# A change to a kernel

A Trainium2 kernel in Tile for eight cores. Each change is traced through the code before it is run; then its result is given, and at the end why.

## The inputs

From the reference program:

~~~python
kernel_name = 'mk_pixart_seq_d1_seqx_r8_355142'
~~~

The reference program's inputs, by name, type and shape, before any split over the cores:

~~~text
x: bfloat16 [32, 128, 128]
cond_1024: bfloat16 [32, 128]
ctx_1024: bfloat16 [32, 77, 128]
L0_xcond_W_mod: bfloat16 [128, 768]
L0_xcond_b_mod: bfloat16 [768]
L0_xcond_W_qkv: bfloat16 [128, 384]
L0_xcond_b_qkv: bfloat16 [384]
L0_xcond_W_proj: bfloat16 [128, 128]
L0_xcond_b_proj: bfloat16 [128]
L0_xcond_W_qc: bfloat16 [128, 128]
L0_xcond_b_qc: bfloat16 [128]
L0_xcond_W_kvc: bfloat16 [128, 256]
L0_xcond_b_kvc: bfloat16 [256]
L0_xcond_W_cproj: bfloat16 [128, 128]
L0_xcond_b_cproj: bfloat16 [128]
L0_xcond_W_mlp1: bfloat16 [128, 512]
L0_xcond_b_mlp1: bfloat16 [512]
L0_xcond_W_mlp2: bfloat16 [512, 128]
L0_xcond_b_mlp2: bfloat16 [128]
~~~

## The kernel

This version passes the check below. Parts that the changes do not touch are left out, as marked.

~~~python
import numpy as np
import ml_dtypes
from concourse import mybir
from concourse.replica_groups import get_dma_mask_from_physical, logical_to_physical_core_id, CoreAddress
BF = mybir.dt.bfloat16
F32 = mybir.dt.float32
I32 = mybir.dt.int32
ALU = mybir.AluOpType
ACT = mybir.ActivationFunctionType
AX = mybir.AxisListType
ET = mybir.EngineType
B, N, H, S, NH, HD, MLP = 4, 128, 128, 77, 16, 8, 512
G = J = 4
EPS = 1e-6
SCALE = HD ** -0.5
LIM = (80.0 / SCALE) ** 2
LIM_QK = LIM ** 0.5
LIM_QC, LIM_KC = 512.0, 100.0
assert LIM_QC * LIM_KC <= LIM * 1.0001
BETA2 = 16.0
def input_shard_spec():
    s = ("core_a", "core_b", "hbm")
    return {"x": (s, None, None), "cond_1024": (s, None), "ctx_1024": (s, None, None)}
LAT = {"pe": 200, "act": 200, "dve": 150, "pool": 90, "dma": 0}
UNITS = {"s": 2, "m": 4}
# ... lines 26 to 28 left out
    def __init__(self, kind):
        self.uses, self.phys, self.kind, self.first = 0, None, kind, None
class Plan:
    def __init__(self):
        self.ops, self.wr, self.rd, self.given = [], {}, {}, {}
    def bank(self, kind="m"):
        return Bank(kind)
    def input(self, key, t):
        self.given[key] = t
    def add(self, alts, fn, r=(), w=(), banks=(), tail=0, name=""):
        o = Op()
        o.alts, o.fn, o.banks, o.tail, o.name = alts, fn, list(banks), tail, name
        o.deps, o.succ, o.fresh, o.t0 = set(), [], [], 0
        for b in o.banks:
            if b.uses == 0:
                o.fresh.append(b)
                b.first = o
            else:
                o.deps.add(b.first)
            b.uses += 1
        for k in r:
            if k in self.wr:
                o.deps |= set(self.wr[k])
            else:
                o.t0 = max(o.t0, self.given[k])
            self.rd.setdefault(k, []).append(o)
        for k in w:
            o.deps |= set(self.rd.get(k, [])) | set(self.wr.get(k, []))
            self.wr[k], self.rd[k] = [o], []
        o.deps.discard(o)
        for d in o.deps:
            d.succ.append(o)
        self.ops.append(o)
        return o
    def solve(self, window, act_cost, spread):
        for o in reversed(self.ops):
            e, c = min(o.alts, key=lambda a: a[1])
            o.rank = c + max([s.rank + LAT[e] for s in o.succ] + [o.tail * spread])
        free = {"pe": 0.0, "act": 0.0, "dve": 0.0, "pool": 0.0}
        unit_free = {k: [0.0] * n for k, n in UNITS.items()}
        in_use = {k: [False] * n for k, n in UNITS.items()}
        uses, left, order = {}, {o: len(o.deps) for o in self.ops}, []
        ready = [o for o in self.ops if not o.deps]
        while ready:
# ... lines 73 to 110 left out
            for n in o.succ:
                left[n] -= 1
                if left[n] == 0:
                    ready.append(n)
        assert len(order) == len(self.ops)
        order.sort(key=lambda o: o.start)
        return max(o.end for o in order), order
    def best(self):
        tries = [(w, a, s) for w in (0, 40, 100, 200) for a in (-100, 0, 100, 200) for s in (0, 500, 1000, 1500, 2000, 3000)]
        t = min(tries, key=lambda t: self.solve(*t)[0])
        return self.solve(*t)[1]
class Direct:
    def __init__(self, run, units):
        self.run, self.units, self.n = run, units, {k: 0 for k in units}
    def bank(self, kind="m"):
        b = Bank(kind)
        b.phys = self.units[kind][self.n[kind] % len(self.units[kind])]
        self.n[kind] += 1
        return b
    def add(self, alts, fn, r=(), w=(), banks=(), tail=0, name=""):
        self.run(alts[0][0], fn, banks)
def kernel(tc, ins, outs):
    nc = tc.nc
    W = {k[len("L0_xcond_"):]: v for k, v in ins.items() if k.startswith("L0_xcond_")}
    cst_dram = nc.inline_tensor(np.eye(128, dtype=np.float32).astype(ml_dtypes.bfloat16), name="cst_table")
    hb_dram = nc.inline_tensor(np.kron(np.eye(NH), np.ones((HD, HD))).astype(ml_dtypes.bfloat16), name="head_table")
    with (
        tc.sbuf_pool(name="w", bufs=1) as wp,
        tc.psum_pool(name="ps", bufs=1) as ps,
    ):
        gath = wp.tile([128, 8, 4 * H], BF, name="gath")
        with tc.collective(replica_groups=[list(range(8))], shared_outs=[gath[:]], sems=B) as cc:
            body(tc, nc, outs[0], ins, W, cst_dram, hb_dram, wp, ps, gath, cc)
def dve_c(n, k=65):
    return n / 0.96 + k
def act_c(n, k=51):
    return n / 1.2 + k
def body(tc, nc, out, ins, W, cst_dram, hb_dram, wp, ps, gath, cc):
    pe, dve, act, pool = nc.tensor, nc.vector, nc.scalar, nc.gpsimd
    act.preload_act_table_set("natural_log_exp_and_others")
    E = {"pe": pe, "dve": dve, "act": act, "pool": pool}
    unit_tiles = {"s": [ps.tile([128, 1024], F32, name=f"pair{i}") for i in range(UNITS["s"])],
                  "m": [ps.tile([128, 512], F32, name=f"bank{i}") for i in range(UNITS["m"])]}
    def tl(shape, dt, name):
        return wp.tile(shape, dt, name=name)
    def mm(o, l, r, start=True, stop=True):
        pe.matmul(o, lhsT=l, rhs=r, start=start, stop=stop, skip_group_check=True)
    x = tl([128, B, H], BF, "x")
    cnd = tl([B, H], BF, "cnd")
    ctx = tl([S, B, H], BF, "ctx")
    cst = tl([128, 128], BF, "cst")
    hb = tl([128, 128], BF, "hb")
    wmod = tl([128, 6 * H], BF, "wmod")
    wqkv = tl([128, 3 * H], BF, "wqkv")
    wkvc = tl([128, 2 * H], BF, "wkvc")
    wproj = tl([128, H], BF, "wproj")
    wqc = tl([128, H], BF, "wqc")
    wcp = tl([128, H], BF, "wcp")
    w1 = tl([128, MLP], BF, "w1")
    w2 = tl([128, 4, H], BF, "w2")
    brow = {}
    e0 = tl([128, 128], BF, "e0")
# ... lines 173 to 175 left out
        brow[k] = tl([128, n], BF, k)
# ... lines 177 to 184 left out
    okt = tl([128, B + 1], F32, "okt")
# ... lines 186 to 188 left out
    dve.memset(mhalf[:], -0.5)
    def bsl(k, a=0, n=128):
        return brow[k][:, a:a + n]
    def bias_load(eng, k):
        eng.dma_start(out=brow[k][0:1, :], in_=W[k][:].unsqueeze(0))
    xs = [ins["x"][b].rearrange("(p q) h -> q p h", q=4) for b in range(B)]
    nc.sync.dma_start(out=x[:, 0], in_=xs[0])
    act.dma_start(out=cnd[:], in_=ins["cond_1024"][:, :])
    nc.sync.dma_start(out=wmod[:], in_=W["W_mod"][:, :])
    act.dma_start(out=cst[:], in_=cst_dram[:, :])
    nc.sync.dma_start(out=x[:, 1], in_=xs[1])
    act.dma_start(out=wqkv[:], in_=W["W_qkv"][:, :])
    nc.sync.dma_start(out=x[:, 2], in_=xs[2])
    act.dma_start(out=x[:, 3], in_=xs[3])
    nc.sync.dma_start(out=hb[:], in_=hb_dram[:, :])
    nc.sync.dma_start(out=ctx[:], in_=ins["ctx_1024"].rearrange("b s h -> s b h"))
    nc.sync.dma_start(out=wkvc[:], in_=W["W_kvc"][:, :])
    nc.sync.dma_start(out=wproj[:], in_=W["W_proj"][:, :])
    bias_load(pool, "b_mod")
    bias_load(pool, "b_qkv")
    nc.sync.dma_start(out=wqc[:], in_=W["W_qc"][:, :])
# ... lines 210 to 215 left out
    bias_load(nc.sync, "b_mlp2")
    nc.sync.dma_start(out=w1[:], in_=W["W_mlp1"][:, :])
    bias_load(nc.sync, "b_mlp1")
    ident = cst[:, :]
    wkm_t = tl([128, J * 136], BF, "wkm")
    wkcm_t = tl([128, J * 136], BF, "wkcm")
    vp = tl([128, B, NH, HD + 1], BF, "vp")
    vcp = tl([S, B, NH, HD + 1], BF, "vcp")
    rows = tl([128, 2 * B + 1, H], BF, "rows")
    pool.memset(wkm_t[:], 0.0)
    pool.memset(wkcm_t[:], 0.0)
    pool.memset(vp[:], 1.0)
    pool.memset(vcp[:], 1.0)
    pool.memset(rows[:], 0.0)
    wkm = wkm_t[:, 0:512].rearrange("p (j c) -> p j c", j=J)
    wkcm = wkcm_t[:, 0:512].rearrange("p (j c) -> p j c", j=J)
    def masked_fill(t, src):
        dst = t[:].rearrange("p (j r) -> p j r", j=J)[:, :, 0:128].rearrange("p j (g r) -> p j g r", g=G)[:, :, :, 0:HD]
        return lambda e, _: E[e].tensor_copy(dst, src.rearrange("p (g j d) -> p j g d", g=G, j=J))
    ex = tl([128, B], F32, "ex")
    cT = tl([128, B], BF, "cT")
    cTr = tl([128, B, 128], BF, "cTr")
    mod = tl([128, 4, B], F32, "mod")
    xh = tl([128, B, H], BF, "xh")
    xnT = tl([128, B, N], BF, "xnT")
    qT = tl([128, B, N], BF, "qT")
    km = tl([128, B, J, N], BF, "km")
    ch = tl([S, B, H], BF, "ch")
    ctxT = tl([128, B, S], BF, "ctxT")
    kcm = tl([128, J, B, S], BF, "kcm")
    gates = tl([128, 2, B, H], BF, "gates")
    wpg = tl([128, B, H], BF, "wpg")
    w2g = tl([128, B, 4, H], BF, "w2g")
    vbs = tl([128, 2], BF, "vbs")
    pt = tl([128, 2, B, G, J * 128], BF, "pt")
    rec = tl([128, 2, B, NH], F32, "rec")
    on = tl([128, 2, B, NH, HD], BF, "on")
    oT = tl([128, 2, B, N], BF, "oT")
    x1 = tl([128, B, H], F32, "x1")
    x2 = tl([128, B, H], F32, "x2")
    xh2 = tl([128, 2, B, H], BF, "xh2")
    xt2 = tl([128, B, N], BF, "xt2")
    qc = tl([128, B, N], BF, "qc")
# ... lines 259 to 261 left out
    mv = tl([128, 4, B, 2], F32, "mv")
    rs = tl([128, 4, B], F32, "rs")
    ve = tl([128, 4, B], F32, "ve")
    nm = tl([128, 4, B], F32, "nm")
    sq = tl([128, B, 2, N], BF, "sq")
    skc = tl([128, B, S], BF, "skc")
    gm = tl([128, 128], F32, "gm")
    lam = tl([128, 1], F32, "lam")
    bq = tl([128, 128], BF, "bq")
    junk = tl([128, 64], BF, "junk")
# ... lines 272 to 276 left out
    def f32(bk, *shape):
        n = int(np.prod(shape))
        v = unit_tiles[bk.kind][bk.phys][:, 0:n]
        if len(shape) == 2:
            v = v.rearrange("p (a b) -> p a b", a=shape[0])
        return v
    def bf(bk, *shape):
        n = int(np.prod(shape))
        v = unit_tiles[bk.kind][bk.phys][:].bitcast(BF)[:, 0:n]
        if len(shape) == 2:
            v = v.rearrange("p (a b) -> p a b", a=shape[0])
        return v
    def copy(e, o, i):
        (act.copy if e == "act" else E[e].tensor_copy)(o, i)
    def flexc(n):
        return [("dve", dve_c(n)), ("act", act_c(n))]
    P128 = 75
    def lnorm_stats(p, i, b, src, key, P=128):
        p.add([("dve", 202)], lambda e, _: dve.bn_stats(out=st[0:P, i, b, 0:6], in_=src), r=[key], w=[("st", i, b)], name=f"st{i}{b}")
        p.add([("dve", 78)], lambda e, _: dve.bn_aggr(out=mv[0:P, i, b], in_=st[0:P, i, b]), r=[("st", i, b)], w=[("mv", i, b)])
    def rstd_act(p, i, bs, P=128):
        a, b = bs[0], bs[-1] + 1
# ... lines 299 to 302 left out
    def rstd_pool(p, i, b):
        p.add([("pool", 505)], lambda e, _: pool.tensor_tensor(out=rs[:, i, b:b + 1], in0=mv[:, i, b, 1:2], in1=mhalf[:], op=ALU.pow),
              r=[("mv", i, b)], w=[("rs", i, b)], name=f"pow{i}{b}")
    def normalize(p, alts, i, b, o, src, skey, okey, P=128):
        if any(e == "pool" for e, _ in alts):
            p.add([("pool", 100)], lambda e, _: pool.tensor_scalar(out=nm[0:P, i, b:b + 1], in0=mv[0:P, i, b, 0:1], scalar1=-1.0, scalar2=1.0,
                                                                   op0=ALU.mult, op1=ALU.mult), r=[("mv", i, b)], w=[("nm", i, b)])
        def f(e, _):
            if e == "pool":
                pool.tensor_scalar(out=o, in0=src, scalar1=nm[0:P, i, b:b + 1], scalar2=rs[0:P, i, b:b + 1], op0=ALU.add, op1=ALU.mult)
            else:
                dve.tensor_scalar(out=o, in0=src, scalar1=mv[0:P, i, b, 0:1], scalar2=rs[0:P, i, b:b + 1], op0=ALU.subtract, op1=ALU.mult)
        p.add(alts, f, r=[skey, ("mv", i, b), ("rs", i, b)] + ([("nm", i, b)] if len(alts) > 1 else []), w=[okey], name=f"norm{i}{b}")
    def modulation(p):
# ... lines 317 to 324 left out
        def f(e, bk):
            mps = f32(bk[0], 4, B)
            for i, ch_ in enumerate((0, 1, 3, 4)):
                mm(mps[:, i], wmod[:, ch_ * H:(ch_ + 1) * H], cT[:], stop=False)
                if ch_ in (1, 4):
                    mm(mps[:, i], e0[:], ones[:, 0:B], start=False, stop=False)
                mm(mps[:, i], bsl("b_mod", ch_ * H), e0[:, 0:1].to_broadcast([128, B]), start=False)
        p.add([("pe", 300)], f, r=["cT", "wmod", "b_mod"], w=["mps"], banks=[m])
        p.add([("dve", 85)], lambda e, bk: dve.tensor_copy(mod[:], f32(bk[0], 4, B)), r=["mps"], w=["mod"], banks=[m], name="mod")
    def transpose_to(p, src, skey, okey, evac, alts, r=(), name=""):
        k = p.bank()
        p.add([("pe", P128)], lambda e, bk: pe.transpose(bf(bk[0], 128), src, ident), r=[skey, "cst"], w=[okey + ("ps",)], banks=[k],
              name="T" + name)
        p.add(alts, lambda e, bk: evac(e, bf(bk[0], 128)), r=[okey + ("ps",)] + list(r), w=[okey], banks=[k], name="tev" + name)
    def affine(e, o, i, s, t):
        if e == "act":
            act.activation(o, i, ACT.Identity, scale=s, bias=t)
        else:
            E[e].tensor_scalar(out=o, in0=i, scalar1=s, scalar2=t, op0=ALU.mult, op1=ALU.add)
    def keep(e, o, i, ok):
        if e == "act":
            act.activation(o, i, ACT.Copy, scale=ok)
        else:
            dve.tensor_scalar(out=o, in0=i, scalar1=ok, scalar2=None, op0=ALU.mult)
    def queries(p, b):
        k = p.bank()
        def fq(e, bk):
            mm(f32(bk[0], 256)[:, 0:128], wqkv[:, 0:H], xnT[:, b], stop=False)
            mm(f32(bk[0], 256)[:, 0:128], bsl("b_qkv"), e0[:], start=False)
            mm(f32(bk[0], 256)[:, 128:256], wqkv[:, H:2 * H], xnT[:, b])
        p.add([("pe", 3 * P128)], fq, r=[("xnT", b), "wqkv", "b_qkv"], w=[("qps", b)], banks=[k])
        return k
    def front(p, b):
        normalize(p, [("dve", 223)], 0, b, xh[:, b], x[:, b], ("x", 0, b), ("xh", b))
        transpose_to(p, xh[:, b], ("xh", b), ("xnT", b), lambda e, i: affine(e, xnT[:, b], i, mod[:, 1, b:b + 1], mod[:, 0, b:b + 1]),
                     [("dve", 252), ("act", 343)], r=["mod"], name=f"x{b}")
        k = p.bank()
        def fk(e, bk):
            for j in range(J):
                mm(f32(bk[0], J, 128)[:, j], wkm[:, j], xnT[:, b])
        p.add([("pe", 4 * P128)], fk, r=[("xnT", b), "wkm"], w=[("kps", b)], banks=[k])
        p.add(flexc(512), lambda e, bk: copy(e, km[:, b], f32(bk[0], J, 128)), r=[("kps", b)], w=[("km", b)], banks=[k], name=f"km{b}")
        q = queries(p, b)
        p.add([("act", act_c(256))], lambda e, bk: act.activation(sq[:, b].rearrange("p a n -> p (a n)"), f32(bk[0], 256), ACT.Square),
              r=[("qps", b)], w=[("sq", b)], banks=[q], name=f"sq{b}")
        n = p.bank()
        def fn(e, bk):
            for a in range(2):
                mm(f32(bk[0], 512)[:, 16 * a:16 * a + 16], sq[:, b, a], hb[:, 0:128:HD])
        p.add([("pe", 60)], fn, r=[("sq", b), "hb"], w=[("nps", b)], banks=[n])
        p.add([("dve", 165)], lambda e, bk: dve.tensor_scalar(out=junk[:, 0:32], in0=f32(bk[0], 512)[:, 0:32], scalar1=LIM_QK, scalar2=0.0,
                                                             op0=ALU.is_gt, op1=ALU.add, accum_out=viol[:, b:b + 1]),
              r=[("nps", b)], w=[("viol", b)], banks=[n])
        p.add([("pe", 30)], lambda e, bk: mm(f32(bk[0], 512)[:, 64:65], ones[:], viol[:, b:b + 1]), r=[("viol", b)], w=[("tot", b)], banks=[n])
# ... lines 379 to 386 left out
    def front_again(p, b):
        q = queries(p, b)
        p.add([("dve", 0)], lambda e, bk: copy(e, qT[:, b], f32(bk[0], 128)), banks=[q])
    def front_v(p, b):
        v = p.bank()
        p.add([("pe", P128)], lambda e, bk: mm(f32(bk[0], 128), xnT[:, b], wqkv[:, 2 * H:3 * H]), r=[("xnT", b), "wqkv"], w=[("vps", b)], banks=[v])
        p.add(flexc(128), lambda e, bk: copy(e, vp[:, b, :, 0:HD], f32(bk[0], NH, HD)), r=[("vps", b)], w=[("vp", b)], banks=[v], name=f"vp{b}")
    def scores(p, i, b, q, keys, nk, rk, safe, scale=SCALE):
        ss = [p.bank("s") for _ in range(2)]
        for half in range(2):
            gs = (2 * half, 2 * half + 1)
            def f(e, bk, gs=gs):
                for j in range(J):
                    for n, g in enumerate(gs):
                        r = slice(32 * g, 32 * g + 32)
                        mm(f32(bk[0], 1024)[0:nk, n * 512 + j * 128:n * 512 + (j + 1) * 128], keys(j)[r], q[r], start=j == 0, stop=j == J - 1)
            p.add([("pe", 4 * P128 + 160)], f, r=rk, w=[("S", i, b, half)], banks=[ss[half]], name=f"S{i}{b}{half}")
        if safe:
            for g in range(G):
                r = slice(32 * g, 32 * g + 32)
                k = p.bank()
                def f(e, bk, r=r, g=g):
                    fp = f32(bk[0], J, 128)
                    for j in range(J):
                        mm(fp[:, j, 0:nk], q[r], keys(j)[r])
                    dve.tensor_reduce(out=ngm[:, g], in_=fp[:, :, 0:nk], axis=AX.X, op=ALU.max, negate=True)
                p.add([("pe", 0)], f, banks=[k])
            def f(e, bk):
                dve.tensor_tensor(out=dg[:], in0=ident.unsqueeze(1).to_broadcast([128, NH, 128]),
                                  in1=ngm[:].rearrange("p g j -> p (g j)").unsqueeze(2).to_broadcast([128, NH, 128]), op=ALU.mult)
                for g in range(G):
                    mm(f32(bk[g // 2], 1024)[0:nk, (g % 2) * 512:(g % 2 + 1) * 512], ones[:, 0:nk],
                       dg[:, 4 * g:4 * g + 4].rearrange("p j n -> p (j n)"), start=False)
            p.add([("dve", 0)], f, banks=ss)
        for half in range(2):
            def f(e, bk, half=half):
                act.activation(pt[0:nk, i, b, 2 * half:2 * half + 2].rearrange("p g n -> p (g n)"), f32(bk[0], 1024)[0:nk, :], ACT.Exp,
                               scale=scale[0:nk, :] if not isinstance(scale, float) else scale)
            p.add([("act", act_c(1024) + (0 if isinstance(scale, float) else 93))], f, r=[("S", i, b, half)] + ([] if isinstance(scale, float) else [("ok", b)]),
                  w=[("pt", i, b, half)], banks=[ss[half]], name=f"exp{i}{b}{half}")
    def values(p, i, b, v, nk, vk):
        o = p.bank()
        for half in range(2):
            def f(e, bk, half=half):
                op = f32(bk[0], NH, HD + 1)
                for h in range(8 * half, 8 * half + 8):
                    mm(op[:, h], pt[0:nk, i, b, h // 4, (h % 4) * 128:(h % 4 + 1) * 128], v[:, h])
            p.add([("pe", 220)], f, r=[("pt", i, b, half), vk], w=[("O", i, b, half)], banks=[o], name=f"PV{i}{b}{half}")
        ok = [("O", i, b, half) for half in range(2)]
        p.add([("dve", 165)], lambda e, bk: dve.reciprocal(rec[:, i, b], f32(bk[0], NH, HD + 1)[:, :, HD]), r=ok, w=[("rec", i, b)], banks=[o],
              name=f"rec{i}{b}")
        p.add([("dve", 202)], lambda e, bk: dve.tensor_tensor(out=on[:, i, b], in0=f32(bk[0], NH, HD + 1)[:, :, 0:HD],
                                                              in1=rec[:, i, b].unsqueeze(2).to_broadcast([128, NH, HD]), op=ALU.mult),
              r=ok + [("rec", i, b)], w=[("on", i, b)], banks=[o], name=f"on{i}{b}")
        transpose_to(p, on[:, i, b].rearrange("p h d -> p (h d)"), ("on", i, b), ("oT", i, b), lambda e, t: copy(e, oT[:, i, b], t),
                     [("dve", 131), ("act", 158)], name=f"o{i}{b}")
    def residual(p, n, b, o, prev, pkey, pairs, bias, rk):
        k = p.bank()
        def f(e, bk):
            pp = f32(bk[0], 128)
            mm(pp, e0[:], bias, stop=False)
            for i, (l, w) in enumerate(pairs):
                mm(pp, l, w, start=False, stop=i == len(pairs) - 1)
        p.add([("pe", (len(pairs) + 1) * P128)], f, r=rk, w=[("rp", n, b)], banks=[k], name=f"proj{n}{b}")
        p.add([("dve", 202)], lambda e, bk: dve.tensor_tensor(out=o, in0=f32(bk[0], 128), in1=prev, op=ALU.add),
              r=[("rp", n, b), pkey], w=[("x", n, b)], banks=[k], name=f"add{n}{b}", tail=(B - 1 - b) if n == 3 else 0)
    def self_scores(p, b, safe=False):
        scores(p, 0, b, qT[:, b], lambda j: km[:, b, j], N, [("qT", b), ("km", b)], safe, SCALE if safe or b else okt[:, 0:1])
    def self_out(p, b):
        values(p, 0, b, vp[:, b], N, ("vp", b))
        residual(p, 1, b, x1[:, b], x[:, b], ("x", 0, b), [(oT[:, 0, b], wpg[:, b])], rows[:, b], [("oT", 0, b), "wpg", "rows_a"])
    def ln2(p, i, b, src, key):
        lnorm_stats(p, i, b, src, key)
        rstd_pool(p, i, b)
        normalize(p, [("dve", 256), ("pool", 425)], i, b, xh2[:, i - 2, b], src, key, ("xh2", i, b))
    def cross_scores(p, b, safe=False):
        ln2(p, 2, b, x1[:, b], ("x", 1, b))
        transpose_to(p, xh2[:, 0, b], ("xh2", 2, b), ("xt2", b), lambda e, t: copy(e, xt2[:, b], t), [("dve", 131), ("act", 158)], name=f"l2{b}")
        k = p.bank()
        def f(e, bk):
            mm(f32(bk[0], 128), bsl("b_qc"), e0[:], stop=False)
            mm(f32(bk[0], 128), wqc[:], xt2[:, b], start=False)
        p.add([("pe", 2 * P128)], f, r=[("xt2", b), "wqc", "b_qc"], w=[("qcp", b)], banks=[k])
        p.add(flexc(128), lambda e, bk: copy(e, qc[:, b], f32(bk[0], 128)), r=[("qcp", b)], w=[("qc", b)], banks=[k], name=f"qc{b}")
        scores(p, 1, b, qc[:, b], lambda j: kcm[:, j, b], S, [("qc", b), "kcm"], safe)
    def cross_out(p, b):
        values(p, 1, b, vcp[:, b], S, "vcp")
        residual(p, 2, b, x2[:, b], x1[:, b], ("x", 1, b), [(oT[:, 1, b], wcp[:])], rows[:, 2 * B], [("oT", 1, b), "wcp", "rows_c"])
    def mlp(p, b):
        ln2(p, 3, b, x2[:, b], ("x", 2, b))
        transpose_to(p, xh2[:, 1, b], ("xh2", 3, b), ("xt3", b), lambda e, t: affine(e, xt3[:, b], t, mod[:, 3, b:b + 1], mod[:, 2, b:b + 1]),
                     [("dve", 252), ("act", 343)], name=f"l3{b}")
        k = p.bank()
        def f(e, bk):
            for c in range(4):
                mm(f32(bk[0], 4, 128)[:, c], bsl("b_mlp1", c * 128), ones[:], stop=False)
                mm(f32(bk[0], 4, 128)[:, c], w1[:, c * 128:(c + 1) * 128], xt3[:, b], start=False)
# ... lines 484 to 490 left out
                 [("hs", b), ("w2g", b), "rows_m"])
    def context_keys(p, bs, ok):
        a, z = bs[0], bs[-1] + 1
        n = (z - a) * S
        for j in range(J):
            k = p.bank()
            p.add([("pe", 200)], lambda e, bk, j=j: mm(f32(bk[0], n), wkcm[:, j], ctxT[:, a:z].rearrange("p b s -> p (b s)")),
                  r=["ctxT", "wkcm"], w=[("kcp", j)], banks=[k])
            def f(e, bk, j=j):
                i, o = f32(bk[0], n), kcm[:, j, a:z].rearrange("p b s -> p (b s)")
                copy(e, o, i) if ok is None else keep(e, o, i, ok)
            p.add([("dve", dve_c(n, 119)), ("act", act_c(n, 144))], f, r=[("kcp", j), "okc"], w=[("kcm", j)], banks=[k], name=f"kcm{j}")
        if isinstance(p, Plan):
            p.wr["kcm"] = sum([p.wr[("kcm", j)] for j in range(J)], [])
    def context(p):
        for b in range(B):
# ... lines 507 to 511 left out
        def f(e, bk):
            for b in range(B):
                pe.transpose(bf(bk[0], B, 128)[:, b, 0:S], ch[:, b], cst[0:S, 0:S])
        p.add([("pe", 4 * P128)], f, r=[("ch", b) for b in range(B)] + ["cst"], w=["ctp"], banks=[k])
        p.add([("dve", 225), ("act", act_c(308))], lambda e, bk: copy(e, ctxT[:], bf(bk[0], B, 128)[:, :, 0:S]), r=["ctp"], w=["ctxT"], banks=[k])
        ctxTf = ctxT[:].rearrange("p b s -> p (b s)")
        k = p.bank()
        p.add([("pe", 200)], lambda e, bk: mm(f32(bk[0], B * S), wkvc[:, 0:H], ctxTf), r=["ctxT", "wkvc"], w=["kplain"], banks=[k])
        p.add([("act", act_c(308))], lambda e, bk: act.activation(skc[:].rearrange("p b s -> p (b s)"), f32(bk[0], B * S), ACT.Square),
              r=["kplain"], w=["skc"], banks=[k])
        n = p.bank()
        def f(e, bk):
            for b in range(B):
                mm(f32(bk[0], 512)[0:S, 16 * b:16 * b + 16], skc[:, b], hb[:, 0:128:HD])
        p.add([("pe", 120)], f, r=["skc", "hb"], w=["npc"], banks=[n])
        p.add([("dve", 200)], lambda e, bk: dve.tensor_scalar(out=junk[0:S, 0:64], in0=f32(bk[0], 512)[0:S, 0:64], scalar1=LIM_KC, scalar2=0.0,
                                                             op0=ALU.is_gt, op1=ALU.add, accum_out=violc[0:S, 0:1]), r=["npc"], w=["vc0"], banks=[n])
        p.add([("pool", 200)], lambda e, _: pool.tensor_scalar(out=bq[:], in0=bsl("b_qc"), scalar1=BETA2 ** -0.5, scalar2=1.0, op0=ALU.mult, op1=ALU.mult),
              r=["b_qc"], w=["bq"])
        g = p.bank()
        def f(e, bk):
            mm(f32(bk[0], 128), wqc[:], wqc[:], stop=False)
            mm(f32(bk[0], 128), bq[:], bq[:], start=False)
# ... lines 535 to 539 left out
        def f(e, bk):
            mm(f32(bk[0], 512)[:, 64:65], ones[:], violc[:, 0:1], stop=False)
            mm(f32(bk[0], 512)[:, 64:65], ones[:], violc[:, 1:2], start=False)
        p.add([("pe", 60)], f, r=["vc0", "vc1"], w=["totc"], banks=[n])
        p.add([("dve", 68)], lambda e, bk: dve.tensor_scalar(out=okt[:, B:B + 1], in0=f32(bk[0], 512)[:, 64:65], scalar1=0.5, scalar2=None, op0=ALU.is_le),
              r=["totc"], w=["okc"], banks=[n])
        context_keys(p, list(range(B)), okt[:, B:B + 1])
        k = p.bank()
        def f(e, bk):
            for b in range(B):
                mm(f32(bk[0], B, H)[0:S, b], ctxT[:, b], wkvc[:, H:2 * H])
        p.add([("pe", 4 * P128)], f, r=["ctxT", "wkvc"], w=["vcps"], banks=[k])
        p.add(flexc(512), lambda e, bk: copy(e, vcp[:, :, :, 0:HD], f32(bk[0], 512)[0:S].rearrange("p (b h d) -> p b h d", b=B, h=NH)),
              r=["vcps"], w=["vcp"], banks=[k])
    def gate(p, i, ch_):
        k = p.bank()
        def f(e, bk):
            gp = f32(bk[0], B, H)
            for b in range(B):
                mm(gp[:, b], cTr[:, b], wmod[:, ch_ * H:(ch_ + 1) * H], stop=False)
                mm(gp[:, b], e0[:], bsl("b_mod", ch_ * H), start=False)
        p.add([("pe", 8 * P128)], f, r=["cTr", "wmod", "b_mod"], w=[("gp", i)], banks=[k])
        p.add(flexc(512), lambda e, bk: copy(e, gates[:, i].rearrange("p b h -> p (b h)"), f32(bk[0], 512)), r=[("gp", i)], w=[("gate", i)],
              banks=[k], name=f"gate{i}")
    def gates_(p):
        p.add([("pool", 550), ("dve", 335)], lambda e, _: E[e].tensor_copy(cTr[:], cT[:].unsqueeze(2).to_broadcast([128, B, 128])), r=["cT"], w=["cTr"])
        gate(p, 0, 2)
        p.add([("pool", 1107), ("dve", 335)], lambda e, _: E[e].tensor_tensor(
            out=wpg[:], in0=gates[:, 0], in1=wproj[:].unsqueeze(1).to_broadcast([128, B, H]), op=ALU.mult), r=[("gate", 0), "wproj"], w=["wpg"])
        k = p.bank()
        def f(e, bk):
            mm(f32(bk[0], 2)[:, 0:1], bsl("b_qkv", 2 * H), e0[:, 0:1])
            mm(f32(bk[0], 2)[:, 1:2], bsl("b_kvc", H), e0[:, 0:1])
        p.add([("pe", 60)], f, r=["b_qkv", "b_kvc"], w=["vb"], banks=[k])
        p.add([("dve", 67)], lambda e, bk: dve.tensor_copy(vbs[:], f32(bk[0], 2)), r=["vb"], w=["vbs"], banks=[k])
        r = p.bank()
        def f(e, bk):
            rp = f32(bk[0], 2, H)
            mm(rp[0:1, 0], vbs[:, 0:1], wproj[:], stop=False)
            mm(rp[0:1, 0], e0[:, 0:1], bsl("b_proj"), start=False)
            mm(rp[0:1, 1], vbs[:, 1:2], wcp[:], stop=False)
            mm(rp[0:1, 1], e0[:, 0:1], bsl("b_cproj"), start=False)
        p.add([("pe", 4 * P128)], f, r=["vbs", "wproj", "wcp", "b_proj", "b_cproj"], w=["rp"], banks=[r])
        p.add([("dve", 600)], lambda e, bk: dve.tensor_tensor(
            out=rows[0:1, 0:B], in0=gates[0:1, 0], in1=f32(bk[0], 2, H)[0:1, 0:1].to_broadcast([1, B, H]), op=ALU.mult),
            r=["rp", ("gate", 0)], w=["rows_a"], banks=[r])
        p.add(flexc(128), lambda e, bk: copy(e, rows[0:1, 2 * B], f32(bk[0], 2, H)[0:1, 1]), r=["rp"], w=["rows_c"], banks=[r])
        gate(p, 1, 5)
        for b in range(B):
            p.add([("pool", 1107), ("dve", 335)], lambda e, _, b=b: E[e].tensor_tensor(
                out=w2g[:, b], in0=w2[:], in1=gates[:, 1, b].unsqueeze(1).to_broadcast([128, 4, H]), op=ALU.mult),
                r=[("gate", 1), "w2"], w=[("w2g", b)])
        p.add([("pool", 1107), ("dve", 335)], lambda e, _: E[e].tensor_tensor(
            out=rows[0:1, B:2 * B], in0=gates[0:1, 1], in1=brow["b_mlp2"][0:1, :].unsqueeze(1).to_broadcast([1, B, H]), op=ALU.mult),
            r=[("gate", 1), "b_mlp2"], w=["rows_m"])
    p = Plan()
    for key, t in ((("x", 0, 0), 2400), ("cnd", 2650), ("wmod", 3400), ("cst", 3700), (("x", 0, 1), 3950), ("wqkv", 4300), (("x", 0, 2), 4500),
                   (("x", 0, 3), 4800), ("b_mod", 4000), ("hb", 5000), ("b_qkv", 4900), ("ctx", 5500), ("wkvc", 5800), ("wproj", 6200), ("wqc", 6500),
                   ("b_qc", 6900), ("b_kvc", 7300), ("b_proj", 7700), ("wcp", 8100), ("b_cproj", 8500), ("w2", 9200), ("b_mlp2", 9500), ("w1", 10000), ("b_mlp1", 10400)):
        p.input(key, t)
    p.add([("act", 1500)], lambda e, _: None)
    p.add([("dve", 1800)], lambda e, _: None)
    p.add([("pool", 4500)], lambda e, _: None)
    p.add([("pool", 230), ("dve", 300)], masked_fill(wkm_t, wqkv[:, H:2 * H]), r=["wqkv"], w=["wkm"])
    p.add([("pool", 230), ("dve", 300)], masked_fill(wkcm_t, wkvc[:, 0:H]), r=["wkvc"], w=["wkcm"])
    modulation(p)
    for b in range(B):
        lnorm_stats(p, 0, b, x[:, b], ("x", 0, b))
# ... lines 608 to 624 left out
    order = p.best()
# ... lines 626 to 637 left out
    def ship(bs):
        with tc.manual_schedule(engines={ET.SP}):
            for b in bs:
                nc.sync.dma_start(out=out[b].rearrange("(p q) f -> q p f", q=4), in_=y[:, b])
            for arm in tc.SwitchCoreId([ET.Pool, ET.SP], n=128):
                rk = arm.logical % 8
                if rk == 0:
                    if bs[0] == 0:
                        cc.wait_entry_barrier(synchronizes=[])
                    for b in bs:
                        part = gath[32 * b:32 * b + 32]
                        cc.wait_inc(cc.sems[b], 4 * (3 * 16 + 4 * 8), acquire=[part])
                        nc.sync.dma_start(out=out.rearrange("(r b) n h -> b r (n h)", b=B)[b].rearrange("r (p m) -> p r m", p=32)[:, 1:8],
                                          in_=part[:, 1:8])
                else:
                    tgt = logical_to_physical_core_id(arm.logical - rk, arm.node_id_4)
                    for b in bs:
                        for q in range(4):
                            cc.remote_dma(gath[32 * b:32 * b + 32, rk, q * H:(q + 1) * H], y[32 * q:32 * q + 32, b],
                                          remote_sem=cc.sems[b], pid=CoreAddress.from_physical(tgt).pnc,
                                          routing_id=arm.pa.rid, dma_engine_mask=get_dma_mask_from_physical(arm.pa.phys, tgt))
    def trace(ops):
        with tc.manual_schedule():
            for o in ops:
                o.fn(o.eng, o.banks)
# ... lines 663 to 671 left out
~~~

## The check

Each version is built for the chip and then run in the instruction-level simulator with its race detector on. The run must end, and the outputs must be finite and agree with the reference within bounds. A version can fail by a data race, a semaphore race, a deadlock, NaN or inf, wrong values, a read of memory that it has not written, or a refusal by the build. The simulator fills memory that was never written with NaN and refuses most reads of bytes that still belong to an earlier tile. Tile gives a tile its slot at its first write; tiles of one tag take their slots in the order in which the code first writes them, while other ready work may be reordered; a deadlock over slots is found when the kernel is built.

## Change 1, to the kernel above

~~~diff
--- before.py
+++ after.py
@@ -1,3 +1,4 @@
+import random
 import numpy as np
 import ml_dtypes
 from concourse import mybir
@@ -10,6 +11,7 @@
 AX = mybir.AxisListType
 ET = mybir.EngineType
 B, N, H, S, NH, HD, MLP = 4, 128, 128, 77, 16, 8, 512
+SP = 80
 G = J = 4
 EPS = 1e-6
 SCALE = HD ** -0.5
@@ -60,10 +62,14 @@
             d.succ.append(o)
         self.ops.append(o)
         return o
-    def solve(self, window, act_cost, spread):
+    def solve(self, window, act_cost, spread, seed=None):
         for o in reversed(self.ops):
             e, c = min(o.alts, key=lambda a: a[1])
             o.rank = c + max([s.rank + LAT[e] for s in o.succ] + [o.tail * spread])
+        if seed is not None:
+            rnd = random.Random(seed)
+            for o in self.ops:
+                o.rank *= rnd.uniform(0.93, 1.07)
         free = {"pe": 0.0, "act": 0.0, "dve": 0.0, "pool": 0.0}
         unit_free = {k: [0.0] * n for k, n in UNITS.items()}
         in_use = {k: [False] * n for k, n in UNITS.items()}
@@ -114,11 +120,12 @@
                     ready.append(n)
         assert len(order) == len(self.ops)
         order.sort(key=lambda o: o.start)
-        return max(o.end for o in order), order
+        return max(o.end + (2100 if o.tail else 0) for o in order), order
     def best(self):
         tries = [(w, a, s) for w in (0, 40, 100, 200) for a in (-100, 0, 100, 200) for s in (0, 500, 1000, 1500, 2000, 3000)]
-        t = min(tries, key=lambda t: self.solve(*t)[0])
-        return self.solve(*t)[1]
+        tries = sorted((self.solve(*t)[0], t) for t in tries)[:8]
+        tries += [(self.solve(*t, i)[0], (*t, i)) for _, t in tries for i in range(40)]
+        return self.solve(*min(tries)[1])[1]
 class Direct:
     def __init__(self, run, units):
         self.run, self.units, self.n = run, units, {k: 0 for k in units}
@@ -133,6 +140,10 @@
     nc = tc.nc
     W = {k[len("L0_xcond_"):]: v for k, v in ins.items() if k.startswith("L0_xcond_")}
     cst_dram = nc.inline_tensor(np.eye(128, dtype=np.float32).astype(ml_dtypes.bfloat16), name="cst_table")
+    mask = np.zeros((128, J, 128), np.float32)
+    for h in range(NH):
+        mask[h * HD:(h + 1) * HD, h % J] = 1.0
+    mk_dram = nc.inline_tensor(mask.astype(ml_dtypes.bfloat16), name="slot_table")
     hb_dram = nc.inline_tensor(np.kron(np.eye(NH), np.ones((HD, HD))).astype(ml_dtypes.bfloat16), name="head_table")
     with (
         tc.sbuf_pool(name="w", bufs=1) as wp,
@@ -140,12 +151,12 @@
     ):
         gath = wp.tile([128, 8, 4 * H], BF, name="gath")
         with tc.collective(replica_groups=[list(range(8))], shared_outs=[gath[:]], sems=B) as cc:
-            body(tc, nc, outs[0], ins, W, cst_dram, hb_dram, wp, ps, gath, cc)
+            body(tc, nc, outs[0], ins, W, cst_dram, hb_dram, mk_dram, wp, ps, gath, cc)
 def dve_c(n, k=65):
     return n / 0.96 + k
 def act_c(n, k=51):
     return n / 1.2 + k
-def body(tc, nc, out, ins, W, cst_dram, hb_dram, wp, ps, gath, cc):
+def body(tc, nc, out, ins, W, cst_dram, hb_dram, mk_dram, wp, ps, gath, cc):
     pe, dve, act, pool = nc.tensor, nc.vector, nc.scalar, nc.gpsimd
     act.preload_act_table_set("natural_log_exp_and_others")
     E = {"pe": pe, "dve": dve, "act": act, "pool": pool}
@@ -160,6 +171,7 @@
     ctx = tl([S, B, H], BF, "ctx")
     cst = tl([128, 128], BF, "cst")
     hb = tl([128, 128], BF, "hb")
+    mk = tl([128, J, 128], BF, "mk")
     wmod = tl([128, 6 * H], BF, "wmod")
     wqkv = tl([128, 3 * H], BF, "wqkv")
     wkvc = tl([128, 2 * H], BF, "wkvc")
@@ -193,14 +205,15 @@
         eng.dma_start(out=brow[k][0:1, :], in_=W[k][:].unsqueeze(0))
     xs = [ins["x"][b].rearrange("(p q) h -> q p h", q=4) for b in range(B)]
     nc.sync.dma_start(out=x[:, 0], in_=xs[0])
-    act.dma_start(out=cnd[:], in_=ins["cond_1024"][:, :])
+    nc.sync.dma_start(out=cnd[:], in_=ins["cond_1024"][:, :])
+    nc.sync.dma_start(out=cst[:], in_=cst_dram[:, :])
     nc.sync.dma_start(out=wmod[:], in_=W["W_mod"][:, :])
-    act.dma_start(out=cst[:], in_=cst_dram[:, :])
     nc.sync.dma_start(out=x[:, 1], in_=xs[1])
-    act.dma_start(out=wqkv[:], in_=W["W_qkv"][:, :])
+    nc.sync.dma_start(out=wqkv[:], in_=W["W_qkv"][:, :])
     nc.sync.dma_start(out=x[:, 2], in_=xs[2])
-    act.dma_start(out=x[:, 3], in_=xs[3])
+    nc.sync.dma_start(out=mk[:], in_=mk_dram[:, :, :])
     nc.sync.dma_start(out=hb[:], in_=hb_dram[:, :])
+    nc.sync.dma_start(out=x[:, 3], in_=xs[3])
     nc.sync.dma_start(out=ctx[:], in_=ins["ctx_1024"].rearrange("b s h -> s b h"))
     nc.sync.dma_start(out=wkvc[:], in_=W["W_kvc"][:, :])
     nc.sync.dma_start(out=wproj[:], in_=W["W_proj"][:, :])
@@ -217,21 +230,14 @@
     nc.sync.dma_start(out=w1[:], in_=W["W_mlp1"][:, :])
     bias_load(nc.sync, "b_mlp1")
     ident = cst[:, :]
-    wkm_t = tl([128, J * 136], BF, "wkm")
-    wkcm_t = tl([128, J * 136], BF, "wkcm")
     vp = tl([128, B, NH, HD + 1], BF, "vp")
     vcp = tl([S, B, NH, HD + 1], BF, "vcp")
-    rows = tl([128, 2 * B + 1, H], BF, "rows")
-    pool.memset(wkm_t[:], 0.0)
-    pool.memset(wkcm_t[:], 0.0)
+    rows = tl([128, 2 * B, H], BF, "rows")
+    ctxT = tl([128, B, SP], BF, "ctxT")
     pool.memset(vp[:], 1.0)
+    pool.memset(ctxT[:], 0.0)
     pool.memset(vcp[:], 1.0)
     pool.memset(rows[:], 0.0)
-    wkm = wkm_t[:, 0:512].rearrange("p (j c) -> p j c", j=J)
-    wkcm = wkcm_t[:, 0:512].rearrange("p (j c) -> p j c", j=J)
-    def masked_fill(t, src):
-        dst = t[:].rearrange("p (j r) -> p j r", j=J)[:, :, 0:128].rearrange("p j (g r) -> p j g r", g=G)[:, :, :, 0:HD]
-        return lambda e, _: E[e].tensor_copy(dst, src.rearrange("p (g j d) -> p j g d", g=G, j=J))
     ex = tl([128, B], F32, "ex")
     cT = tl([128, B], BF, "cT")
     cTr = tl([128, B, 128], BF, "cTr")
@@ -241,12 +247,12 @@
     qT = tl([128, B, N], BF, "qT")
     km = tl([128, B, J, N], BF, "km")
     ch = tl([S, B, H], BF, "ch")
-    ctxT = tl([128, B, S], BF, "ctxT")
-    kcm = tl([128, J, B, S], BF, "kcm")
+    kT = tl([128, B, N], BF, "kT")
+    kcT = tl([128, B, SP], BF, "kcT")
+    kcm = tl([128, J, B, SP], BF, "kcm")
     gates = tl([128, 2, B, H], BF, "gates")
     wpg = tl([128, B, H], BF, "wpg")
     w2g = tl([128, B, 4, H], BF, "w2g")
-    vbs = tl([128, 2], BF, "vbs")
     pt = tl([128, 2, B, G, J * 128], BF, "pt")
     rec = tl([128, 2, B, NH], F32, "rec")
     on = tl([128, 2, B, NH, HD], BF, "on")
@@ -264,7 +270,7 @@
     ve = tl([128, 4, B], F32, "ve")
     nm = tl([128, 4, B], F32, "nm")
     sq = tl([128, B, 2, N], BF, "sq")
-    skc = tl([128, B, S], BF, "skc")
+    skc = tl([128, B, SP], BF, "skc")
     gm = tl([128, 128], F32, "gm")
     lam = tl([128, 1], F32, "lam")
     bq = tl([128, 128], BF, "bq")
@@ -290,7 +296,7 @@
         (act.copy if e == "act" else E[e].tensor_copy)(o, i)
     def flexc(n):
         return [("dve", dve_c(n)), ("act", act_c(n))]
-    P128 = 75
+    P128 = 107
     def lnorm_stats(p, i, b, src, key, P=128):
         p.add([("dve", 202)], lambda e, _: dve.bn_stats(out=st[0:P, i, b, 0:6], in_=src), r=[key], w=[("st", i, b)], name=f"st{i}{b}")
         p.add([("dve", 78)], lambda e, _: dve.bn_aggr(out=mv[0:P, i, b], in_=st[0:P, i, b]), r=[("st", i, b)], w=[("mv", i, b)])
@@ -305,7 +311,7 @@
               r=[("mv", i, b)], w=[("rs", i, b)], name=f"pow{i}{b}")
     def normalize(p, alts, i, b, o, src, skey, okey, P=128):
         if any(e == "pool" for e, _ in alts):
-            p.add([("pool", 100)], lambda e, _: pool.tensor_scalar(out=nm[0:P, i, b:b + 1], in0=mv[0:P, i, b, 0:1], scalar1=-1.0, scalar2=1.0,
+            p.add([("pool", 151)], lambda e, _: pool.tensor_scalar(out=nm[0:P, i, b:b + 1], in0=mv[0:P, i, b, 0:1], scalar1=-1.0, scalar2=1.0,
                                                                    op0=ALU.mult, op1=ALU.mult), r=[("mv", i, b)], w=[("nm", i, b)])
         def f(e, _):
             if e == "pool":
@@ -358,13 +364,10 @@
         normalize(p, [("dve", 223)], 0, b, xh[:, b], x[:, b], ("x", 0, b), ("xh", b))
         transpose_to(p, xh[:, b], ("xh", b), ("xnT", b), lambda e, i: affine(e, xnT[:, b], i, mod[:, 1, b:b + 1], mod[:, 0, b:b + 1]),
                      [("dve", 252), ("act", 343)], r=["mod"], name=f"x{b}")
-        k = p.bank()
-        def fk(e, bk):
-            for j in range(J):
-                mm(f32(bk[0], J, 128)[:, j], wkm[:, j], xnT[:, b])
-        p.add([("pe", 4 * P128)], fk, r=[("xnT", b), "wkm"], w=[("kps", b)], banks=[k])
-        p.add(flexc(512), lambda e, bk: copy(e, km[:, b], f32(bk[0], J, 128)), r=[("kps", b)], w=[("km", b)], banks=[k], name=f"km{b}")
         q = queries(p, b)
+        p.add(flexc(128), lambda e, bk: copy(e, kT[:, b], f32(bk[0], 256)[:, 128:256]), r=[("qps", b)], w=[("kT", b)], banks=[q], name=f"kT{b}")
+        p.add([("dve", 335), ("pool", 1107)], lambda e, _: E[e].tensor_tensor(
+            out=km[:, b], in0=kT[:, b].unsqueeze(1).to_broadcast([128, J, N]), in1=mk[:], op=ALU.mult), r=[("kT", b), "mk"], w=[("km", b)], name=f"km{b}")
         p.add([("act", act_c(256))], lambda e, bk: act.activation(sq[:, b].rearrange("p a n -> p (a n)"), f32(bk[0], 256), ACT.Square),
               r=[("qps", b)], w=[("sq", b)], banks=[q], name=f"sq{b}")
         n = p.bank()
@@ -372,7 +375,7 @@
             for a in range(2):
                 mm(f32(bk[0], 512)[:, 16 * a:16 * a + 16], sq[:, b, a], hb[:, 0:128:HD])
         p.add([("pe", 60)], fn, r=[("sq", b), "hb"], w=[("nps", b)], banks=[n])
-        p.add([("dve", 165)], lambda e, bk: dve.tensor_scalar(out=junk[:, 0:32], in0=f32(bk[0], 512)[:, 0:32], scalar1=LIM_QK, scalar2=0.0,
+        p.add([("dve", 98)], lambda e, bk: dve.tensor_scalar(out=junk[:, 0:32], in0=f32(bk[0], 512)[:, 0:32], scalar1=LIM_QK, scalar2=0.0,
                                                              op0=ALU.is_gt, op1=ALU.add, accum_out=viol[:, b:b + 1]),
               r=[("nps", b)], w=[("viol", b)], banks=[n])
         p.add([("pe", 30)], lambda e, bk: mm(f32(bk[0], 512)[:, 64:65], ones[:], viol[:, b:b + 1]), r=[("viol", b)], w=[("tot", b)], banks=[n])
@@ -389,7 +392,10 @@
         p.add([("dve", 0)], lambda e, bk: copy(e, qT[:, b], f32(bk[0], 128)), banks=[q])
     def front_v(p, b):
         v = p.bank()
-        p.add([("pe", P128)], lambda e, bk: mm(f32(bk[0], 128), xnT[:, b], wqkv[:, 2 * H:3 * H]), r=[("xnT", b), "wqkv"], w=[("vps", b)], banks=[v])
+        def f(e, bk):
+            mm(f32(bk[0], 128), xnT[:, b], wqkv[:, 2 * H:3 * H], stop=False)
+            mm(f32(bk[0], 128), e0[:], bsl("b_qkv", 2 * H), start=False)
+        p.add([("pe", 2 * P128)], f, r=[("xnT", b), "wqkv", "b_qkv"], w=[("vps", b)], banks=[v])
         p.add(flexc(128), lambda e, bk: copy(e, vp[:, b, :, 0:HD], f32(bk[0], NH, HD)), r=[("vps", b)], w=[("vp", b)], banks=[v], name=f"vp{b}")
     def scores(p, i, b, q, keys, nk, rk, safe, scale=SCALE):
         ss = [p.bank("s") for _ in range(2)]
@@ -400,7 +406,7 @@
                     for n, g in enumerate(gs):
                         r = slice(32 * g, 32 * g + 32)
                         mm(f32(bk[0], 1024)[0:nk, n * 512 + j * 128:n * 512 + (j + 1) * 128], keys(j)[r], q[r], start=j == 0, stop=j == J - 1)
-            p.add([("pe", 4 * P128 + 160)], f, r=rk, w=[("S", i, b, half)], banks=[ss[half]], name=f"S{i}{b}{half}")
+            p.add([("pe", 330)], f, r=rk, w=[("S", i, b, half)], banks=[ss[half]], name=f"S{i}{b}{half}")
         if safe:
             for g in range(G):
                 r = slice(32 * g, 32 * g + 32)
@@ -471,7 +477,7 @@
         scores(p, 1, b, qc[:, b], lambda j: kcm[:, j, b], S, [("qc", b), "kcm"], safe)
     def cross_out(p, b):
         values(p, 1, b, vcp[:, b], S, "vcp")
-        residual(p, 2, b, x2[:, b], x1[:, b], ("x", 1, b), [(oT[:, 1, b], wcp[:])], rows[:, 2 * B], [("oT", 1, b), "wcp", "rows_c"])
+        residual(p, 2, b, x2[:, b], x1[:, b], ("x", 1, b), [(oT[:, 1, b], wcp[:])], bsl("b_cproj"), [("oT", 1, b), "wcp", "b_cproj"])
     def mlp(p, b):
         ln2(p, 3, b, x2[:, b], ("x", 2, b))
         transpose_to(p, xh2[:, 1, b], ("xh2", 3, b), ("xt3", b), lambda e, t: affine(e, xt3[:, b], t, mod[:, 3, b:b + 1], mod[:, 2, b:b + 1]),
@@ -491,15 +497,15 @@
                  [("hs", b), ("w2g", b), "rows_m"])
     def context_keys(p, bs, ok):
         a, z = bs[0], bs[-1] + 1
-        n = (z - a) * S
+        n = (z - a) * SP
+        if ok is None:
+            k = p.bank()
+            p.add([("pe", 0)], lambda e, bk: mm(f32(bk[0], n), wkvc[:, 0:H], ctxT[:, a:z].rearrange("p b s -> p (b s)")), banks=[k])
+            p.add([("dve", 0)], lambda e, bk: copy(e, kcT[:, a:z].rearrange("p b s -> p (b s)"), f32(bk[0], n)), banks=[k])
         for j in range(J):
-            k = p.bank()
-            p.add([("pe", 200)], lambda e, bk, j=j: mm(f32(bk[0], n), wkcm[:, j], ctxT[:, a:z].rearrange("p b s -> p (b s)")),
-                  r=["ctxT", "wkcm"], w=[("kcp", j)], banks=[k])
-            def f(e, bk, j=j):
-                i, o = f32(bk[0], n), kcm[:, j, a:z].rearrange("p b s -> p (b s)")
-                copy(e, o, i) if ok is None else keep(e, o, i, ok)
-            p.add([("dve", dve_c(n, 119)), ("act", act_c(n, 144))], f, r=[("kcp", j), "okc"], w=[("kcm", j)], banks=[k], name=f"kcm{j}")
+            p.add([("dve", 230), ("pool", 750)], lambda e, _, j=j: E[e].tensor_tensor(
+                out=kcm[:, j, a:z], in0=kcT[:, a:z], in1=mk[:, j, 0:SP].unsqueeze(1).to_broadcast([128, z - a, SP]), op=ALU.mult),
+                r=["kcT", "mk"], w=[("kcm", j)], name=f"kcm{j}")
         if isinstance(p, Plan):
             p.wr["kcm"] = sum([p.wr[("kcm", j)] for j in range(J)], [])
     def context(p):
@@ -513,18 +519,18 @@
             for b in range(B):
                 pe.transpose(bf(bk[0], B, 128)[:, b, 0:S], ch[:, b], cst[0:S, 0:S])
         p.add([("pe", 4 * P128)], f, r=[("ch", b) for b in range(B)] + ["cst"], w=["ctp"], banks=[k])
-        p.add([("dve", 225), ("act", act_c(308))], lambda e, bk: copy(e, ctxT[:], bf(bk[0], B, 128)[:, :, 0:S]), r=["ctp"], w=["ctxT"], banks=[k])
+        p.add([("dve", 225), ("act", act_c(308))], lambda e, bk: copy(e, ctxT[:, :, 0:S], bf(bk[0], B, 128)[:, :, 0:S]), r=["ctp"], w=["ctxT"], banks=[k])
         ctxTf = ctxT[:].rearrange("p b s -> p (b s)")
-        k = p.bank()
-        p.add([("pe", 200)], lambda e, bk: mm(f32(bk[0], B * S), wkvc[:, 0:H], ctxTf), r=["ctxT", "wkvc"], w=["kplain"], banks=[k])
-        p.add([("act", act_c(308))], lambda e, bk: act.activation(skc[:].rearrange("p b s -> p (b s)"), f32(bk[0], B * S), ACT.Square),
-              r=["kplain"], w=["skc"], banks=[k])
+        kc = p.bank()
+        p.add([("pe", 270)], lambda e, bk: mm(f32(bk[0], B * SP), wkvc[:, 0:H], ctxTf), r=["ctxT", "wkvc"], w=["kplain"], banks=[kc])
+        p.add([("act", act_c(320))], lambda e, bk: act.activation(skc[:].rearrange("p b s -> p (b s)"), f32(bk[0], B * SP), ACT.Square),
+              r=["kplain"], w=["skc"], banks=[kc])
         n = p.bank()
         def f(e, bk):
             for b in range(B):
-                mm(f32(bk[0], 512)[0:S, 16 * b:16 * b + 16], skc[:, b], hb[:, 0:128:HD])
+                mm(f32(bk[0], 512)[0:S, 16 * b:16 * b + 16], skc[:, b, 0:S], hb[:, 0:128:HD])
         p.add([("pe", 120)], f, r=["skc", "hb"], w=["npc"], banks=[n])
-        p.add([("dve", 200)], lambda e, bk: dve.tensor_scalar(out=junk[0:S, 0:64], in0=f32(bk[0], 512)[0:S, 0:64], scalar1=LIM_KC, scalar2=0.0,
+        p.add([("dve", 131)], lambda e, bk: dve.tensor_scalar(out=junk[0:S, 0:64], in0=f32(bk[0], 512)[0:S, 0:64], scalar1=LIM_KC, scalar2=0.0,
                                                              op0=ALU.is_gt, op1=ALU.add, accum_out=violc[0:S, 0:1]), r=["npc"], w=["vc0"], banks=[n])
         p.add([("pool", 200)], lambda e, _: pool.tensor_scalar(out=bq[:], in0=bsl("b_qc"), scalar1=BETA2 ** -0.5, scalar2=1.0, op0=ALU.mult, op1=ALU.mult),
               r=["b_qc"], w=["bq"])
@@ -543,12 +549,15 @@
         p.add([("pe", 60)], f, r=["vc0", "vc1"], w=["totc"], banks=[n])
         p.add([("dve", 68)], lambda e, bk: dve.tensor_scalar(out=okt[:, B:B + 1], in0=f32(bk[0], 512)[:, 64:65], scalar1=0.5, scalar2=None, op0=ALU.is_le),
               r=["totc"], w=["okc"], banks=[n])
-        context_keys(p, list(range(B)), okt[:, B:B + 1])
-        k = p.bank()
-        def f(e, bk):
+        p.add([("dve", dve_c(320, 119)), ("act", act_c(320, 144))], lambda e, bk: keep(e, kcT[:].rearrange("p b s -> p (b s)"), f32(bk[0], B * SP), okt[:, B:B + 1]),
+              r=["kplain", "okc"], w=["kcT"], banks=[kc], name="kcT")
+        context_keys(p, list(range(B)), okt)
+        k = p.bank()
+        def f(e, bk):
+            mm(f32(bk[0], B, H)[0:S], e0[:, 0:S], bsl("b_kvc", H).unsqueeze(1).to_broadcast([128, B, H]), stop=False)
             for b in range(B):
-                mm(f32(bk[0], B, H)[0:S, b], ctxT[:, b], wkvc[:, H:2 * H])
-        p.add([("pe", 4 * P128)], f, r=["ctxT", "wkvc"], w=["vcps"], banks=[k])
+                mm(f32(bk[0], B, H)[0:S, b], ctxT[:, b, 0:S], wkvc[:, H:2 * H], start=False)
+        p.add([("pe", 8 * P128)], f, r=["ctxT", "wkvc", "b_kvc"], w=["vcps"], banks=[k])
         p.add(flexc(512), lambda e, bk: copy(e, vcp[:, :, :, 0:HD], f32(bk[0], 512)[0:S].rearrange("p (b h d) -> p b h d", b=B, h=NH)),
               r=["vcps"], w=["vcp"], banks=[k])
     def gate(p, i, ch_):
@@ -566,24 +575,9 @@
         gate(p, 0, 2)
         p.add([("pool", 1107), ("dve", 335)], lambda e, _: E[e].tensor_tensor(
             out=wpg[:], in0=gates[:, 0], in1=wproj[:].unsqueeze(1).to_broadcast([128, B, H]), op=ALU.mult), r=[("gate", 0), "wproj"], w=["wpg"])
-        k = p.bank()
-        def f(e, bk):
-            mm(f32(bk[0], 2)[:, 0:1], bsl("b_qkv", 2 * H), e0[:, 0:1])
-            mm(f32(bk[0], 2)[:, 1:2], bsl("b_kvc", H), e0[:, 0:1])
-        p.add([("pe", 60)], f, r=["b_qkv", "b_kvc"], w=["vb"], banks=[k])
-        p.add([("dve", 67)], lambda e, bk: dve.tensor_copy(vbs[:], f32(bk[0], 2)), r=["vb"], w=["vbs"], banks=[k])
-        r = p.bank()
-        def f(e, bk):
-            rp = f32(bk[0], 2, H)
-            mm(rp[0:1, 0], vbs[:, 0:1], wproj[:], stop=False)
-            mm(rp[0:1, 0], e0[:, 0:1], bsl("b_proj"), start=False)
-            mm(rp[0:1, 1], vbs[:, 1:2], wcp[:], stop=False)
-            mm(rp[0:1, 1], e0[:, 0:1], bsl("b_cproj"), start=False)
-        p.add([("pe", 4 * P128)], f, r=["vbs", "wproj", "wcp", "b_proj", "b_cproj"], w=["rp"], banks=[r])
-        p.add([("dve", 600)], lambda e, bk: dve.tensor_tensor(
-            out=rows[0:1, 0:B], in0=gates[0:1, 0], in1=f32(bk[0], 2, H)[0:1, 0:1].to_broadcast([1, B, H]), op=ALU.mult),
-            r=["rp", ("gate", 0)], w=["rows_a"], banks=[r])
-        p.add(flexc(128), lambda e, bk: copy(e, rows[0:1, 2 * B], f32(bk[0], 2, H)[0:1, 1]), r=["rp"], w=["rows_c"], banks=[r])
+        p.add([("pool", 1107), ("dve", 335)], lambda e, _: E[e].tensor_tensor(
+            out=rows[0:1, 0:B], in0=gates[0:1, 0], in1=brow["b_proj"][0:1, :].unsqueeze(1).to_broadcast([1, B, H]), op=ALU.mult),
+            r=[("gate", 0), "b_proj"], w=["rows_a"])
         gate(p, 1, 5)
         for b in range(B):
             p.add([("pool", 1107), ("dve", 335)], lambda e, _, b=b: E[e].tensor_tensor(
@@ -593,15 +587,14 @@
             out=rows[0:1, B:2 * B], in0=gates[0:1, 1], in1=brow["b_mlp2"][0:1, :].unsqueeze(1).to_broadcast([1, B, H]), op=ALU.mult),
             r=[("gate", 1), "b_mlp2"], w=["rows_m"])
     p = Plan()
-    for key, t in ((("x", 0, 0), 2400), ("cnd", 2650), ("wmod", 3400), ("cst", 3700), (("x", 0, 1), 3950), ("wqkv", 4300), (("x", 0, 2), 4500),
-                   (("x", 0, 3), 4800), ("b_mod", 4000), ("hb", 5000), ("b_qkv", 4900), ("ctx", 5500), ("wkvc", 5800), ("wproj", 6200), ("wqc", 6500),
-                   ("b_qc", 6900), ("b_kvc", 7300), ("b_proj", 7700), ("wcp", 8100), ("b_cproj", 8500), ("w2", 9200), ("b_mlp2", 9500), ("w1", 10000), ("b_mlp1", 10400)):
+    for key, t in ((("x", 0, 0), 2460), ("cnd", 2760), ("cst", 3100), ("wmod", 3750), (("x", 0, 1), 3950), ("wqkv", 4350), (("x", 0, 2), 4650),
+                   ("mk", 5050), ("hb", 5350), (("x", 0, 3), 5650), ("b_mod", 4700), ("b_qkv", 5200), ("ctx", 6200), ("wkvc", 6500), ("wproj", 6900),
+                   ("wqc", 7200), ("b_qc", 7600), ("b_kvc", 7900), ("b_proj", 8300), ("wcp", 8700), ("b_cproj", 9000), ("w2", 9700),
+                   ("b_mlp2", 10000), ("w1", 10500), ("b_mlp1", 10800)):
         p.input(key, t)
     p.add([("act", 1500)], lambda e, _: None)
     p.add([("dve", 1800)], lambda e, _: None)
-    p.add([("pool", 4500)], lambda e, _: None)
-    p.add([("pool", 230), ("dve", 300)], masked_fill(wkm_t, wqkv[:, H:2 * H]), r=["wqkv"], w=["wkm"])
-    p.add([("pool", 230), ("dve", 300)], masked_fill(wkcm_t, wkvc[:, 0:H]), r=["wkvc"], w=["wkcm"])
+    p.add([("pool", 4000)], lambda e, _: None)
     modulation(p)
     for b in range(B):
         lnorm_stats(p, 0, b, x[:, b], ("x", 0, b))
~~~

### Trace

1. Hunks in order.
 - Imports and constants: `import random`, `SP = 80`.
 - `solve` gains `seed`; the returned time weighs `o.tail`; `best` tries the 8 best settings with 40 seeds each.
 - A mask table `mk_dram` goes to `body`; new SBUF tile `mk` [128, 4, 128] bf16.
 - Loads move from the ACT queue to SP.
 - `wkm_t`, `wkcm_t` and `masked_fill` go. `rows` shrinks to 2B rows. `ctxT` becomes [128, B, 80] and gets a memset.
 - `kT`, `kcT` are new; `kcm` and `skc` get 80 columns; `vbs` goes.
 - `front`: keys leave the `queries` bank into `kT`, then `km = kT * mk`.
 - `front_v` adds its bias on the PE. `scores` changes only a cost. `cross_out` takes `bsl("b_cproj")`.
 - `context_keys` and `context` use a plain `kcT` times the mask; bank `kc` lives longer.
 - `gates_` loses the `vbs`/`rp` block. Input times and the first pool op change.

2. Search. The seeded ranks only multiply priorities; readiness still comes from `left[n]`. Tuples `(time, t)` compare as numbers even when `t` has 3 or 4 entries. `min(tries)[1]` is solved again with the same seed, so `Bank.phys` belongs to the returned order. Bank admission in `solve` is left out, so whether a try can stall with `kc` held longer cannot be read.

3. Mask against the old fill. Old writes went to column 136j + 32g + d, read back at 128j + c, so c = 8j + 32g + d, which is head 4g + j in block j. New: `mask[h * HD:(h + 1) * HD, h % J] = 1.0`. For h = 0, partitions 0–7, j = 0; h = 6, partitions 48–55, j = 2 (g = 1, 32 + 16 = 48); h = 15, partitions 120–127, j = 3. They agree.

4. `front`. `fq` writes 0:128 in two matmuls, then 128:256 with start. Does that last start harm the first group? Per the Trainium skill's PSUM page, a first matmul clears bits of the bank and not data; the first group is already complete, so it stands. `kT` reads 128:256, [128, 128] fp32 to bf16. `km` multiplies `kT[:, b].unsqueeze(1).to_broadcast([128, J, N])` by `mk[:]`, both [128, 4, 128] in SBUF, so DVE or Pool may run it. The key `("kT", b)` is written before `("km", b)` reads it.

5. `front_v` bias. `e0[:]` as lhsT against `bsl("b_qkv", 256)` repeats the bias row over 128 tokens, in the form `residual` uses with `e0`. The softmax weights sum to one after division, so a bias in v replaces the old row `vbs @ wproj`. `rows_a` keeps gate times `b_proj`, and `cross_out` keeps `b_cproj`; the arithmetic balances. `rows[:, 2 * B]` has no printed reader left.

6. `ctxT`. Columns 77–79 get zeros from `pool.memset(ctxT[:], 0.0)`; columns 0–76 are overwritten by the evacuation `ctxT[:, :, 0:S]`. The pad is therefore written before `kplain` reads all 320 columns (1280 B of one 2048 B bank). `skc` is written whole and read as `skc[:, b, 0:S]`, 77 columns, into `[0:S, ...]`, 77 partitions. That site was trimmed.

7. `vcps`. The first matmul has lhsT `e0[:, 0:S]` (77 columns), rhs [128, 4, 128] with a zero step, out 77 × 512 in one bank. Then b = 0..3 accumulate with lhsT `ctxT[:, b, 0:S]`, 77 columns, out `[0:S, b]`. Trimmed too. The start covers the bank on quadrants 0–2, all that the later writes touch.

8. `kcT` and `kcm`. `keep` scales 320 columns of bank `kc` into `kcT`, after `okc`. For j = 0, 2, 3, `kcm[:, j, 0:4]` = [128, 4, 80] from `kcT[:, 0:4]` and `mk[:, j, 0:80]` broadcast to [128, 4, 80]. Shapes agree; `p.wr["kcm"]` collects the four writers. In the `ok is None` path, `kcT` is recomputed first, in order.

9. Who reads `kcm`? The printed `cross_scores` is context in the diff and stays: `scores(p, 1, b, qc[:, b], lambda j: kcm[:, j, b], S, ...)`. With `kcm` now [128, J, B, SP], `kcm[:, j, b]` is [128, 80], while nk = S = 77. Is it cut inside `scores`? The matmul is `mm(f32(bk[0], 1024)[0:nk, n * 512 + j * 128:...], keys(j)[r], q[r], ...)`. For b = 0, half 0, j = 0, g = 0: out `[0:77, 0:128]`, lhsT `kcm[0:32, 0, 0, :]` = [32, 80], rhs `qc[0:32, 0]` = [32, 128]. `r` selects partitions only; no slice to nk follows.

10. What does that product mean? The Trainium skill's TensorE page states that a matmul computes `lhsT.T @ rhs`; here that is [80, 128], stored into an output of [77, 128]. Before the change `kcm[:, j, b]` was [128, 77] and matched. Middle trip j = 2, g = 1: lhsT `kcm[32:64, 2, 0, :]`, again 80 columns against 77 partitions; last trip b = 3, half 1, j = 3, g = 3: the same. Every cross-attention score matmul disagrees by 3.

11. Does the safe path differ? `mm(fp[:, j, 0:nk], q[r], keys(j)[r])` has out [128, 77] and rhs [32, 80]: a second mismatch, in the free dimension, wherever `redo` (left out) calls `cross_scores` with safe set. Self-attention stays consistent: nk = N = 128 and `km[:, b, j]` is [128, 128].

12. Could the mismatch be harmless? The three extra rows would be zero scores in partitions 77–79 that `exp` with `[0:nk]` never reads, so no wrong number would follow if the instruction were accepted with 80 stationary columns. Yet the operand shapes of the matmul contradict each other, and the output pattern names 77 partitions. The Trainium skill does not say how the builder words such a refusal.

13. Remaining places. SBUF: `mk` 1024 B, `kT` 1024 B, `kcT` 640 B come against two removed tiles of 1088 B; growth is small. The DMA moves change the issuing queue only; `mk` is loaded before its readers. `cc` semaphores and counts (4 × (48 + 32)) are untouched.

14. Weighing. Masks, biases, padding and banks close on the printed lines; the bank admission of `solve` stays unseen. The untrimmed `kcm[:, j, b]` meets nk = 77 in every cross-score matmul, on every schedule, while the kernel is being built. The forecast is a refusal of the matmul for its operand shapes; the remaining chance is that the extra three columns are tolerated.

Verdict before the run: the build refuses it (chance of passing: 14 in 100).

### Result

The version was refused by the build.

~~~text
AssertionError: matmul output partition dimension mismatch: expected 80 (lhsT free dimension), but got 77
~~~

## Trying a fix

Steps 9 and 10 found it: 80 is the SP width of `kcm[:, j, b]` as lhsT, and 77 is nk = S in the output. Cutting the keys in `cross_scores` mends both the score matmul and the safe-path rhs of step 11, while the padding stays.

~~~diff
--- before.py
+++ after.py
@@ -475,5 +475,5 @@
         p.add([("pe", 2 * P128)], f, r=[("xt2", b), "wqc", "b_qc"], w=[("qcp", b)], banks=[k])
         p.add(flexc(128), lambda e, bk: copy(e, qc[:, b], f32(bk[0], 128)), r=[("qcp", b)], w=[("qc", b)], banks=[k], name=f"qc{b}")
-        scores(p, 1, b, qc[:, b], lambda j: kcm[:, j, b], S, [("qc", b), "kcm"], safe)
+        scores(p, 1, b, qc[:, b], lambda j: kcm[:, j, b, 0:S], S, [("qc", b), "kcm"], safe)
     def cross_out(p, b):
         values(p, 1, b, vcp[:, b], S, "vcp")
~~~

The lhsT becomes [32, 77] against a 77-partition output, and the safe path gets a [32, 77] rhs for its 77 columns. No bank, tile or wait changes. The other printed users of padded tiles, `skc` and the value matmuls on `ctxT`, are cut already. The remaining risk is a second fault behind this one: a left-out `redo` line, the merged `vcps` group, or a bias row. The likelier outcome is a pass. Chance of passing: 84 in 100.

The patched version passed the check.

The run confirms that, with the keys cut to `S` columns, the build accepts the kernel and the check passes; the patched version was not run on a chip. Whether the cross-score safe path was built rests on the left-out `redo`. The patch cures the fault for the check, adds no order and gives up nothing: the padding to `SP` stays, and no further printed place needs mending. The list of cut users above is not full: `kplain`, the writes of `skc` and `kcT` and the mask products still take all `SP` columns, and there both sides have the same width.

## Why change 1 failed

The rule that decides the case is that, outside the DoubleRow modes, a matmul's output partition count must equal the free size of lhsT. The build's message states it, and it follows from the Trainium skill's TensorE page, where a matmul computes `lhsT.T @ rhs`. Before the change `kcm` was declared with `S` columns, so the uncut lambda and nk had the same width; that protected the line. `kplain` may take all padded columns, since it reads them as rhs and its output has the same width, `B * SP`.

On a chip. The build refuses this version, so no program exists and nothing reaches a chip.

The trace in hindsight. The forecast was right, and steps 9 and 10 decided it. Step 13 is false in a detail: the DMA moves do not "change the issuing queue only", since `cst` now goes before `wmod` and `x[:, 3]` after `mk` and `hb`; the result does not turn on it. Its "two removed tiles of 1088 B" recounts right (4 × 136 × 2), yet its growth list omits the padding of `ctxT`, `kcm` and `skc`; the growth stays small. Step 12's doubt, whether three extra stationary columns are tolerated, is settled: the build refuses them. Step 11's second mismatch is gone from the printed lines of the patched version. Step 2 rested on left-out lines of `solve`; the patched version built, so no stall stopped it there.

To carry over. When a tile's free dimension is padded, list every reader of that tile, including those outside the diff that pass it through a lambda, and check, outside the DoubleRow modes, that each matmul's lhsT free size still equals its output's partition count, and its rhs free size its output's free size.
